# Attention loop: probability transposes moved from the tensor engine to 32×32 vector-engine blocks, with a two-slot `probs_t` and a reordered schedule on three engines

A Trainium2 kernel in raw Bass, reviewed for correctness before it was run.

## The reference

~~~python
import numpy as np
import jax
import jax.numpy as jnp
def _softmax(x, axis=-1):
    return jax.nn.softmax(x, axis=axis)
def _gelu(x):
    return jax.nn.gelu(x, approximate=True)
def _silu(x):
    return jax.nn.silu(x)
def _sigmoid(x):
    return jax.nn.sigmoid(x)
def _layernorm(x, axis=-1, eps=1e-05):
    m = jnp.mean(x, axis=axis, keepdims=True)
    v = jnp.var(x, axis=axis, keepdims=True)
    return (x - m) / jnp.sqrt(v + eps)
def _scatter_add(tgt, idx, src, axis=0):
    return tgt.at[idx].add(src)
def _segment_sum(src, seg, n):
    return jax.ops.segment_sum(src, seg, n)
kernel_name = 'mk_flamingo_gated_d1_seqx_r8_3b58e6'
def setup_inputs(seed: int=0):
    np.random.seed(seed)
    _w = jnp.asarray
    def _rec_inputs():
        import jax
        import jax.numpy as jnp
        _rk = jax.random.key(seed)
        x = 7.22e-05 + 1 * jax.random.normal(jax.random.fold_in(_rk, 1), (8, 128, 512), jnp.float32)
        _lenS = 128 - jax.random.randint(jax.random.fold_in(_rk, 7), (8,), 0, max(1, 128 // 4) + 1, jnp.int32)
        _lenS2 = 128 - jax.random.randint(jax.random.fold_in(_rk, 8), (8,), 0, max(1, 128 // 4) + 1, jnp.int32)
        _ctx_4096P = jax.random.normal(jax.random.fold_in(_rk, 11), (8, 16, 512), jnp.float32)
        _ctx_4096c = jax.random.dirichlet(jax.random.fold_in(_rk, 511), 0.3 * jnp.ones((16,), jnp.float32), (8, 128))
        _ctx_4096t = jnp.einsum('bsk,bkd->bsd', _ctx_4096c, _ctx_4096P)
        _ctx_4096t = _ctx_4096t * jax.lax.rsqrt(jnp.mean(jnp.square(_ctx_4096t)) + 1e-12) * 0.953939
        ctx_4096 = 4.13588e-05 + 0.999923 * (_ctx_4096t + 0.3 * jax.random.normal(jax.random.fold_in(_rk, 611), (8, 128, 512), jnp.float32))
        _validS = jnp.arange(128)[None, :] < _lenS[:, None]
        _validS2 = jnp.arange(128)[None, :] < _lenS2[:, None]
        _causal = jnp.tril(jnp.ones((128, 128), dtype=bool))
        mask_BxSxS2_bk0 = jnp.logical_not(jnp.broadcast_to(_validS2[:, None, :], (8, 128, 128)))
        _g = jax.random.normal(jax.random.fold_in(_rk, 9001), (2, 1), jnp.float32)
        _g = jnp.sign(_g) * jnp.maximum(jnp.abs(_g), 1.0) + (_g == 0) * 1.0
        g_xattn = _g[0]
        g_ffn = _g[1]
        return (x, ctx_4096, mask_BxSxS2_bk0, g_xattn, g_ffn)
    x, ctx_4096, mask_BxSxS2_bk0, g_xattn, g_ffn = _rec_inputs()
    def _L0_xattn_setup():
        import jax, jax.numpy as jnp
        import numpy as np
        B, LQ, LK, D, H, DH = (2, 128, 128, 512, 32, 128)
        EPS = 1e-05
        def _rmsnorm(x, weight):
            var = jnp.mean(jnp.square(x), axis=-1, keepdims=True)
            return x * jax.lax.rsqrt(var + EPS) * weight
        key = jax.random.key(seed)
        ks = jax.random.split(key, 8)
        scale = 0.02
        return {'hidden_states': jax.random.normal(ks[0], (B, LQ, D), jnp.float32), 'key_value_states': jax.random.normal(ks[1], (B, LK, D), jnp.float32), 'attention_mask': jax.random.randint(ks[2], (B, LQ, LK), 0, 2) > 0, 'position_bias': jax.random.normal(ks[3], (H, LQ, LK), jnp.float32), 'ln_weight': jnp.ones((D,), jnp.float32), 'w_q': jax.random.normal(ks[4], (H * DH, D), jnp.float32) * scale, 'w_k': jax.random.normal(ks[5], (H * DH, D), jnp.float32) * scale, 'w_v': jax.random.normal(ks[6], (H * DH, D), jnp.float32) * scale, 'w_out': jax.random.normal(ks[7], (D, H * DH), jnp.float32) * scale}
    _L0_xattn_all = _L0_xattn_setup()
    _L0_xattn_in = {k: v for k, v in _L0_xattn_all.items() if k in ('position_bias', 'ln_weight', 'w_q', 'w_k', 'w_v', 'w_out')}
    del _L0_xattn_all
    def _L0_ffn_setup():
        import jax, jax.numpy as jnp
        import numpy as np
        N_EXPERTS = 28
        TOP_K = 2
        RANK = 8
        LORA_ALPHA = 16
        SCALING = LORA_ALPHA / RANK
        TEMP = 1.0
        key = jax.random.key(seed)
        ks = jax.random.split(key, 5)
        B, S, D_IN, D_OUT = (4, 256, 512, 512)
        x = jax.random.normal(ks[0], (B, S, D_IN), dtype=jnp.float32)
        base_W = jax.random.normal(ks[1], (D_OUT, D_IN), dtype=jnp.float32) * (1.0 / np.sqrt(D_IN))
        gate_W = jax.random.normal(ks[2], (N_EXPERTS, D_IN), dtype=jnp.float32) * (1.0 / np.sqrt(D_IN))
        lora_A = jax.random.normal(ks[3], (N_EXPERTS, RANK, D_IN), dtype=jnp.float32) * (1.0 / np.sqrt(D_IN))
        lora_B = jax.random.normal(ks[4], (N_EXPERTS, D_OUT, RANK), dtype=jnp.float32) * 0.01
        return {'x': x, 'base_W': base_W, 'gate_W': gate_W, 'lora_A': lora_A, 'lora_B': lora_B}
    _L0_ffn_all = _L0_ffn_setup()
    _L0_ffn_in = {k: v for k, v in _L0_ffn_all.items() if k in ('base_W', 'gate_W', 'lora_A', 'lora_B')}
    del _L0_ffn_all
    return {'x': x, 'ctx_4096': ctx_4096, 'mask_BxSxS2_bk0': mask_BxSxS2_bk0, 'g_xattn': g_xattn, 'g_ffn': g_ffn, 'L0_xattn_position_bias': _L0_xattn_in['position_bias'], 'L0_xattn_ln_weight': _L0_xattn_in['ln_weight'], 'L0_xattn_w_q': _L0_xattn_in['w_q'], 'L0_xattn_w_k': _L0_xattn_in['w_k'], 'L0_xattn_w_v': _L0_xattn_in['w_v'], 'L0_xattn_w_out': _L0_xattn_in['w_out'], 'L0_ffn_base_W': _L0_ffn_in['base_W'], 'L0_ffn_gate_W': _L0_ffn_in['gate_W'], 'L0_ffn_lora_A': _L0_ffn_in['lora_A'], 'L0_ffn_lora_B': _L0_ffn_in['lora_B']}
def reference(x, ctx_4096, mask_BxSxS2_bk0, g_xattn, g_ffn, L0_xattn_position_bias, L0_xattn_ln_weight, L0_xattn_w_q, L0_xattn_w_k, L0_xattn_w_v, L0_xattn_w_out, L0_ffn_base_W, L0_ffn_gate_W, L0_ffn_lora_A, L0_ffn_lora_B):
    import jax
    import jax.numpy as jnp
    def _L0_xattn_ref(hidden_states, key_value_states, attention_mask, position_bias, ln_weight, w_q, w_k, w_v, w_out):
        import jax, jax.numpy as jnp
        import numpy as np
        B, LQ, LK, D, H, DH = (2, 128, 128, 512, 32, 128)
        EPS = 1e-05
        def _rmsnorm(x, weight):
            var = jnp.mean(jnp.square(x), axis=-1, keepdims=True)
            return x * jax.lax.rsqrt(var + EPS) * weight
        x = _rmsnorm(hidden_states, ln_weight)
        b, lq, _ = x.shape
        lk = key_value_states.shape[1]
        h_q = (x @ w_q.T).reshape(b, lq, H, DH)
        h_k = (key_value_states @ w_k.T).reshape(b, lk, H, DH)
        h_v = (key_value_states @ w_v.T).reshape(b, lk, H, DH)
        score = jnp.einsum('bqhd,bkhd->bhqk', h_q, h_k)
        score = score + position_bias[None]
        m = attention_mask[:, None]
        score = jnp.where(m, score, -jnp.inf)
        score = jax.nn.softmax(score, axis=-1)
        score = jnp.where(m, score, 0.0)
        attn = jnp.einsum('bhqk,bkhd->bqhd', score, h_v).reshape(b, lq, H * DH)
        out = attn @ w_out.T
        return hidden_states + out
    def _L0_ffn_ref(x, base_W, gate_W, lora_A, lora_B):
        import jax, jax.numpy as jnp
        import numpy as np
        N_EXPERTS = 28
        TOP_K = 2
        RANK = 8
        LORA_ALPHA = 16
        SCALING = LORA_ALPHA / RANK
        TEMP = 1.0
        B, S, D_in = x.shape
        xf = x.reshape(B * S, D_in)
        base = xf @ base_W.T
        logits = xf @ gate_W.T
        top_vals, top_idx = jax.lax.top_k(logits, TOP_K)
        top_probs = jax.nn.softmax(top_vals / TEMP, axis=-1)
        N = xf.shape[0]
        gate_full = jnp.zeros((N, N_EXPERTS), dtype=xf.dtype).at[jnp.arange(N)[:, None], top_idx].add(top_probs)
        h = jnp.einsum('nd,erd->ner', xf, lora_A)
        h = h * (gate_full * SCALING)[:, :, None]
        lora_out = jnp.einsum('ner,eor->no', h, lora_B)
        out = base + lora_out
        return out.reshape(B, S, -1)
    x = x + jnp.tanh(g_xattn[0]) * _L0_xattn_ref(_layernorm(x, axis=-1), ctx_4096, mask_BxSxS2_bk0, L0_xattn_position_bias, L0_xattn_ln_weight, L0_xattn_w_q, L0_xattn_w_k, L0_xattn_w_v, L0_xattn_w_out)
    x = x + jnp.tanh(g_ffn[0]) * _L0_ffn_ref(_layernorm(x, axis=-1), L0_ffn_base_W, L0_ffn_gate_W, L0_ffn_lora_A, L0_ffn_lora_B)
    return x
_drawn_inputs = setup_inputs
def setup_inputs(seed=0):
    import zlib
    import numpy as np
    out = dict(_drawn_inputs(seed))
    spreads = {'L0_xattn_ln_weight': (1.0, 0.562)}
    factors = {'L0_ffn_gate_W': 3.194, 'L0_ffn_lora_A': 3.051, 'L0_ffn_lora_B': 3.097}
    for name, (base, spread) in spreads.items():
        noise = np.random.default_rng([zlib.crc32(name.encode()), seed]).standard_normal(out[name].shape)
        drawn = base * np.exp(spread * noise) if base else spread * noise
        out[name] = jnp.asarray(drawn.astype(out[name].dtype))
    for name, factor in factors.items():
        out[name] = (out[name] * factor).astype(out[name].dtype)
    return out
~~~

## The kernel before

This version passed the check below.

Parts that the change does not touch are left out, as marked.

~~~python
from contextlib import ExitStack
import concourse.bass as bass
from concourse import mybir
F32 = mybir.dt.float32
F32R = mybir.dt.float32r
U8 = mybir.dt.uint8
U32 = mybir.dt.uint32
ALU = mybir.AluOpType
ACT = mybir.ActivationFunctionType
AX = mybir.AxisListType
P = 128
B, S, D = 8, 128, 512
H, DH = 32, 128
E, R, TOP = 28, 8, 2
SCALING = 16 / R
EPS = 1e-5
NEG = -1e30
T = B * S
C = D // P
HP = 2
NPH = H // HP
HALF = T // 2
UNITS = HP * 2
BU = B // 2
QK = 2 * UNITS
VC = B // 2
PROJ = QK + VC
BANKS = 4
WQ, WK, WV, WO = range(4)
WN = C * HP * DH
ER = E * R
ERH = ER // 2
G = B // 2
LG = 256
def build(nc, x, ctx_t, weights, bias, mask, g_x, g_f, ln_w, out):
    ctx = ExitStack()
    with ctx:
        def sb(name, shape, dt=F32):
            return ctx.enter_context(nc.sbuf_tensor(name, shape, dt))
        def sem(name):
            return ctx.enter_context(nc.semaphore(name))
        def bank(name):
            return ctx.enter_context(nc.psum_tensor(name, [P, 512], F32))
        xt_hi, xt_lo = sb("xt_hi", [P, C, T], F32R), sb("xt_lo", [P, C, T], F32R)
        ct_hi, ct_lo = sb("ct_hi", [P, C, T], F32R), sb("ct_lo", [P, C, T], F32R)
        w_hi, w_lo = sb("w_hi", [P, 4, WN], F32R), sb("w_lo", [P, 4, WN], F32R)
        w_raw = sb("w_raw", [P, 4, WN])
        qt, kt = sb("qt", [P, HP, T]), sb("kt", [P, HP, T])
        v_sb = sb("v_sb", [P, B, HP * DH])
        at_hi, at_lo = sb("at_hi", [P, HP, T], F32R), sb("at_lo", [P, HP, T], F32R)
        acc = sb("acc", [P, B, D])
        bias_sb = sb("bias_sb", [P, HP, S])
        comb = sb("comb", [P, HP, B, S])
        mask_u8 = sb("mask_u8", [P, B, S], U8)
        mask_add = sb("mask_add", [P, B, S])
        row_any = sb("row_any", [P, B])
        probs = sb("probs", [P, UNITS, BU, S])
        probs_t = sb("probs_t", [P, BU, S])
        neg_max, row_sum, row_scale = (sb(n, [P, UNITS, BU]) for n in ("neg_max", "row_sum", "row_scale"))
        ident = sb("ident", [P, P])
        lnw = sb("lnw", [P, D])
        gates = sb("gates", [P, 2])
        tanh_g = sb("tanh_g", [P, 2])
        stats = sb("stats", [P, B, 6])
        mean_var = sb("mean_var", [P, B, 2])
        pow_half = sb("pow_half", [P, B])
        var_e, rstd, newton = sb("var_e", [P, B]), sb("rstd", [P, B]), sb("newton", [P, B])
        rms = sb("rms", [P, B])
        shift = sb("shift", [P, B])
        warm = sb("warm", [P, 1])
        expert_id = sb("expert_id", [P, E])
        top_v, top_i, top_f = sb("top_v", [P, B, 8]), sb("top_i", [P, B, 8], U32), sb("top_f", [P, B, 8])
        gap, e_gap, gate1, gate2 = (sb(n, [P, B]) for n in ("gap", "e_gap", "gate1", "gate2"))
        pick1, pick2 = sb("pick1", [P, G, E]), sb("pick2", [P, G, E])
        hg = sb("hg", [P, G, ER])
        hgt_hi, hgt_lo = sb("hgt_hi", [ERH, 2, 2, P], F32R), sb("hgt_lo", [ERH, 2, 2, P], F32R)
        score_ps = [bank(f"score_ps{i}") for i in range(2)]
        turn_ps, pv_ps = bank("turn_ps"), bank("pv_ps")
        proj_ps = [bank(f"proj_ps{i}") for i in range(BANKS)]
        ctx_raw = [t[:, i, :] for t in (qt, kt) for i in range(HP)]
        xn = comb[:, :, :, :].rearrange("p h (a b) s -> p (h a) (b s)", b=D // S)
        xf = v_sb[:, :, :].rearrange("p (i n) d -> p i (n d)", n=2)
        result = probs[:, :, :, :].rearrange("p n b s -> p n (b s)")
        x_again = [w_raw[:, i // 2, (i % 2) * D:(i % 2 + 1) * D] for i in range(6)] + [qt[:, 0, i * D:(i + 1) * D] for i in range(2)]
        base_w = [w[:, 0:2, :].rearrange("p a (c n) -> p (a c) n", n=D) for w in (w_hi, w_lo)]
        lg_w = [w[:, 2, :].rearrange("p (c n) -> p c n", n=LG) for w in (w_hi, w_lo)]
        lb_w = [w[0:ERH, 3, :].rearrange("p (e n) -> p e n", n=D) for w in (w_hi, w_lo)]
        xn_ps = [score_ps[0], score_ps[1], turn_ps, pv_ps]
        at_last = (ct_hi, ct_lo)
        wo_last = (ct_hi[:, HP, :], ct_lo[:, HP, :])
        LAST = NPH - 1
        def half(t):
            return slice(t * HALF, (t + 1) * HALF)
        def lg_ps(i):
            return (turn_ps, pv_ps)[i % G // 2][:, (i % 2) * LG:(i % 2 + 1) * LG]
        hgt_ps = proj_ps[3][0:ERH, :].rearrange("p (i e s) -> p i e s", i=2, e=2)
        x_in = [sem(f"x_in{i}") for i in range(4)]
        ctx_in = [[sem(f"ctx_in{c}_{t}") for c in range(C)] for t in range(2)]
        w_in = [sem(f"w_in{k}") for k in range(4)]
        wk_half_in, wk_half_hi, wk_half_lo = sem("wk_half_in"), sem("wk_half_hi"), sem("wk_half_lo")
        bias_in, mask_in, small_in = sem("bias_in"), sem("mask_in"), sem("small_in")
        x2_in = [sem(f"x2_in{i}") for i in range(B)]
        stored = [sem(f"stored{i}") for i in range(UNITS)]
        w_hi_done = [sem(f"w_hi_done{k}") for k in range(4)]
        w_lo_done = [sem(f"w_lo_done{k}") for k in range(4)]
        ctx_hi_done, ctx_lo_done = sem("ctx_hi_done"), sem("ctx_lo_done")
        ident_zero, ident_done, pow_const, ids_done = sem("ident_zero"), sem("ident_done"), sem("pow_const"), sem("ids_done")
        dve_step = sem("dve_step")
        var_done, rstd0_done = sem("var_done"), sem("rstd0_done")
        xn_done, xt_turned = sem("xn_done"), sem("xt_turned")
        xt_hi_done, xt_lo_done = sem("xt_hi_done"), sem("xt_lo_done")
        acc_done = sem("acc_done")
        mask_done, comb_done, tanh_done = sem("mask_done"), sem("comb_done"), sem("tanh_done")
        proj_done, proj_copied = sem("proj_done"), sem("proj_copied")
        scores_done, biased, max_done = sem("scores_done"), sem("biased"), sem("max_done")
        exp_done, scaled, probs_done = sem("exp_done"), sem("scaled"), sem("probs_done")
        turned, turn_copied = sem("turned"), sem("turn_copied")
        pv_done, at_hi_done, at_split = sem("pv_done"), sem("at_hi_done"), sem("at_split")
        out_done, first_share = sem("out_done"), sem("first_share")
        resid_done, shift_done = sem("resid_done"), sem("shift_done")
# ... lines 121 to 236 left out
        def _(act):
# ... lines 238 to 246 left out
            def v_dst(m):
                return v_sb[:, 2 * m:2 * m + 2, :].rearrange("p b d -> p (b d)")
            def exps(a, u):
                act.wait_ge(max_done, a * UNITS + (u + 1))
                for i in range(BU):
                    e = act.activation(probs[:, u, i, :], probs[:, u, i, :], ACT.Exp,
                                       bias=neg_max[:, u, i:i + 1], accum_out=row_sum[:, u, i:i + 1])
                e.then_inc(exp_done, 1)
            def lead_at(a, u, hi=at_hi):
                act.wait_ge(pv_done, a * UNITS + (u + 1))
                act.activation(hi[:, u % HP, half(u // HP)], pv_ps[:, :], ACT.Copy).then_inc(at_hi_done, 1)
            def lead_xt(i):
                act.wait_ge(xt_turned, i + 1)
                act.activation(xt_hi[:, :, i * P:(i + 1) * P], xn_ps[i % G][:, :].rearrange("p (c s) -> p c s", c=C),
                               ACT.Copy).then_inc(xt_hi_done, 1)
            act.wait_ge(pow_const, 1)
            act.activation(warm[:, :], pow_half[:, 0:1], ACT.Exp)
            def lead_ctx(c, t):
                act.wait_ge(ctx_in[t][c], 16)
                act.activation(ct_hi[:, c, half(t)], ctx_raw[c][:, half(t)], ACT.Copy).then_inc(ctx_hi_done, 1)
            act.wait_ge(wk_half_in, 16)
            act.activation(w_hi[:, WK, 0:WN // 2], w_raw[:, WK, 0:WN // 2], ACT.Copy).then_inc(wk_half_hi, 1)
            lead_ctx(0, 0)
            lead_ctx(1, 0)
            act.wait_ge(w_in[WK], 16)
            act.activation(w_hi[:, WK, WN // 2:WN], w_raw[:, WK, WN // 2:WN], ACT.Copy).then_inc(w_hi_done[WK], 1)
            lead_ctx(2, 0)
            lead_ctx(3, 0)
            for c in range(C):
                lead_ctx(c, 1)
            for m in range(UNITS - 1):
                copy_proj(0, m, m % BANKS, q_or_k(2 * m + 1))
            lead(WV, 0)
            copy_proj(0, UNITS - 1, UNITS - 1, q_or_k(2 * UNITS - 1))
            for m in range(2):
                copy_proj(0, UNITS + m, m, v_dst(m))
            act.wait_ge(small_in, 48)
            act.activation(tanh_g[:, :], gates[:, :], ACT.Tanh).then_inc(tanh_done, 1)
            lead(WQ, 0)
            lead_xt(0)
            lead_xt(1)
            copy_proj(0, UNITS + 2, 2, v_dst(2))
            lead_xt(2)
            lead_xt(3)
            copy_proj(0, UNITS + 3, 0, q_or_k(0))
            for i in range(G, B):
                lead_xt(i)
            for m in range(1, UNITS):
                copy_proj(0, UNITS + 3 + m, m % 3, q_or_k(2 * m))
            lead(WQ, 1)
            copy_proj(0, PROJ - 1, 3, v_dst(3))
            for k in (WK, WV):
                lead(k, 1)
            lead(WO, 0)
            def iteration(p):
                a = p - 1
                def chunk(n):
                    copy_proj(p, n, n % BANKS, q_or_k(n) if n < QK else v_dst(n - QK))
                exps(a, 0)
                chunk(0)
                exps(a, 1)
                chunk(1)
                chunk(2)
                exps(a, 2)
                lead_at(a, 0)
                chunk(3)
                exps(a, 3)
                lead_at(a, 1)
                for n in (4, 5, 6):
                    chunk(n)
                lead_at(a, 2)
                chunk(7)
                lead_at(a, 3)
                if isinstance(p, int):
                    return
                for n in range(QK, PROJ):
                    chunk(n)
                for k in (WQ, WK, WV):
                    lead(k, p + 1)
                act.wait_ge(out_done, p * B)
                lead(WO, p)
            with act.Fori(1, LAST) as p:
                iteration(p)
            iteration(LAST)
            def last_v(m):
                copy_proj(LAST, QK + m, m, v_dst(m))
            lead(WQ, NPH)
            lead(WK, NPH)
            last_v(0)
            exps(LAST, 0)
            last_v(1)
            last_v(2)
            exps(LAST, 1)
            last_v(3)
            lead(WO, LAST, wo_last[0])
            lead_at(LAST, 0, at_last[0])
            exps(LAST, 2)
            lead(WV, NPH)
            lead_at(LAST, 1, at_last[0])
            exps(LAST, 3)
            lead_at(LAST, 2, at_last[0])
            lead_at(LAST, 3, at_last[0])
            def norm_xf(i):
                act.wait_ge(shift_done, i // G + 1)
                if i >= G:
                    act.wait_ge(xf_turned, i - G + 1)
                act.activation(xf[:, i % G, :], acc[:, i, :], ACT.Identity, bias=shift[:, i:i + 1],
                               scale=rstd[:, i:i + 1]).then_inc(xf_done, 1)
            def lead_xf(i):
                act.wait_ge(xf_turned, i + 1)
                act.activation(xt_hi[:, :, i * P:(i + 1) * P], score_ps[i % 2][:, :].rearrange("p (c s) -> p c s", c=C),
                               ACT.Copy).then_inc(xf_hi_done, 1)
            def exp_gap(g):
                act.wait_ge(gap_done, g + 1)
                act.activation(e_gap[:, g * G:(g + 1) * G], gap[:, g * G:(g + 1) * G], ACT.Exp).then_inc(e_gap_done, 1)
            def lead_hg(n):
                act.wait_ge(hg_turned, n + 1)
                if n:
                    act.wait_ge(ffn_done, 2 * n)
                act.activation(hgt_hi[:, :, :, :], hgt_ps, ACT.Copy).then_inc(hg_hi_done, 1)
            for i in range(G):
                norm_xf(i)
            for i in range(G):
                lead_xf(i)
            act.wait_ge(first_share, B)
            lead(WO, NPH)
            for i in range(G, B):
# ... lines 374 to 382 left out
        def _(dve):
# ... lines 384 to 426 left out
                ordered(dve.tensor_tensor(newton[:, at], rstd[:, at], rstd[:, at], ALU.mult))
                ordered(dve.tensor_tensor(newton[:, at], newton[:, at], mean_var[:, at, 1], ALU.mult))
                dve.tensor_scalar(var_e[:, at], newton[:, at], EPS, None, ALU.add).then_inc(var_done, 1)
            def norm_x(g):
                at, tiles = group(g)
                refine(2 * g + 2, rms[:, at], var_e[:, at], newton[:, at])
                if g == 0:
                    dve.wait_ge(small_in, 48)
                def layer(i):
                    dve.tensor_scalar(acc[:, i, :], acc[:, i, :], mean_var[:, i, 0:1], rstd[:, i:i + 1],
                                      ALU.subtract, ALU.mult).then_inc(acc_done, 1)
                layer(tiles[0])
                for i in tiles:
                    if i + 1 in tiles:
                        layer(i + 1)
                    dve.wait_ge(acc_done, i + 1)
                    if g:
                        dve.wait_ge(xt_turned, i - G + 1)
                    dve.scalar_tensor_tensor(out=xn[:, i % G, :], in0=acc[:, i, :], scalar=rms[:, i:i + 1], in1=lnw[:, :],
                                             op0=ALU.mult, op1=ALU.mult).then_inc(xn_done, 1)
            x_stats(0)
            ordered(x_stats(1))
            variances(0)
            x_stats(2)
            rms_variances(0)
            ordered(x_stats(3))
            variances(G)
            norm_x(0)
            rms_variances(1)
            for i in range(G):
                rest_xt(i, xt_hi_done, xt_lo_done, xn_ps)
            norm_x(1)
            dve.wait_ge(mask_in, 16)
            dve.tensor_scalar(mask_add[:, :, :], mask_u8[:, :, :], 1.0, -NEG, ALU.subtract, ALU.mult).then_inc(mask_done, 1)
            for i in range(G, B):
                rest_xt(i, xt_hi_done, xt_lo_done, xn_ps)
            ordered(dve.tensor_reduce(row_any[:, :], mask_u8[:, :, :], AX.X, ALU.max))
            def add_bias(a, u):
                j, t = u % HP, u // HP
                dve.wait_ge(scores_done, a * UNITS + (u + 1))
                dve.wait_ge(comb_done, a * HP + (j + 1))
                dve.tensor_tensor(probs[:, u, :, :], score_ps[u % 2][:, :].rearrange("p (b s) -> p b s", b=BU),
                                  comb[:, j, t * BU:(t + 1) * BU, :], ALU.add).then_inc(biased, 1)
                dve.wait_ge(biased, a * UNITS + (u + 1))
                dve.tensor_reduce(neg_max[:, u, :], probs[:, u, :, :], AX.X, ALU.max, negate=True).then_inc(max_done, 1)
            def normalise(a, u):
                t = u // HP
                dve.wait_ge(exp_done, a * UNITS + (u + 1))
                dve.reciprocal(row_scale[:, u, :], row_sum[:, u, :]).then_inc(scaled, 1)
                dve.wait_ge(scaled, a * (2 * UNITS) + (2 * u + 1))
                dve.tensor_tensor(row_scale[:, u, :], row_scale[:, u, :], row_any[:, t * BU:(t + 1) * BU],
                                  ALU.mult).then_inc(scaled, 1)
                dve.wait_ge(scaled, a * (2 * UNITS) + (2 * u + 2))
                dve.tensor_tensor(probs[:, u, :, :], probs[:, u, :, :],
                                  row_scale[:, u, :].unsqueeze(2).to_broadcast([P, BU, S]), ALU.mult).then_inc(probs_done, 1)
            def copy_turned(a, u):
                dve.wait_ge(turned, a * UNITS + (u + 1))
                dve.tensor_copy(probs_t[:, :, :], turn_ps[:, :].rearrange("p (b s) -> p b s", b=BU)).then_inc(turn_copied, 1)
            def rest_at(a, u, hi=at_hi, lo=at_lo):
                dve.wait_ge(at_hi_done, a * UNITS + (u + 1))
                to = (slice(0, P), u % HP, half(u // HP))
                dve.tensor_tensor(lo[to], pv_ps[:, :], hi[to].bitcast(F32), ALU.subtract).then_inc(at_split, 1)
            def add_out(a, b):
                dve.wait_ge(out_done, a * B + (b + 1))
                dve.tensor_tensor(acc[:, b, :], proj_ps[b % BANKS][:, :], acc[:, b, :], ALU.add).then_inc(acc_done, 1)
            def iteration(a):
                add_bias(a, 0)
                add_bias(a, 1)
                normalise(a, 0)
                normalise(a, 1)
                copy_turned(a, 0)
                add_bias(a, 2)
                rest_at(a, 0)
                copy_turned(a, 1)
                add_bias(a, 3)
                normalise(a, 2)
                rest_at(a, 1)
                normalise(a, 3)
                copy_turned(a, 2)
                rest_at(a, 2)
                copy_turned(a, 3)
                rest_at(a, 3)
                if isinstance(a, int):
                    return
                for b in range(B):
                    add_out(a, b)
            with dve.Fori(0, LAST - 1) as a:
                iteration(a)
            iteration(LAST - 1)
            dve.wait_ge(tanh_done, 1)
            dve.wait_ge(acc_done, B * LAST)
            def residual(i):
                dve.wait_ge(x2_in[i], 16)
                dve.scalar_tensor_tensor(out=acc[:, i, :], in0=acc[:, i, :], scalar=tanh_g[:, 0:1], in1=x_again[i],
                                         op0=ALU.mult, op1=ALU.add).then_inc(resid_done, 1)
            def last_out(i):
                dve.wait_ge(resid_done, i + 1)
                dve.wait_ge(out_done, (LAST - 1) * B + i + 1)
                dve.scalar_tensor_tensor(out=acc[:, i, :], in0=proj_ps[i % BANKS][:, :], scalar=tanh_g[:, 0:1],
                                         in1=acc[:, i, :], op0=ALU.mult, op1=ALU.add).then_inc(acc_done, 1)
            def statistics(i):
                dve.wait_ge(acc_done, B * LAST + i + 1)
                return dve.bn_stats(stats[:, i, :], acc[:, i, :])
            def second_norm(g):
                at = slice(g * G, (g + 1) * G)
                refine(5 + g, rstd[:, at], var_e[:, at], newton[:, at])
                dve.scalar_tensor_tensor(out=shift[:, at], in0=mean_var[:, at, 0], scalar=-1.0, in1=rstd[:, at],
                                         op0=ALU.mult, op1=ALU.mult).then_inc(shift_done, 1)
            def best(g):
                for i in range(g * G, (g + 1) * G):
                    dve.wait_ge(logits_done, i // 2 * 2 + 2)
                    m = dve.max(top_v[:, i, :], lg_ps(i)[:, ER:ER + E])
                ordered(m)
                at = slice(g * G, (g + 1) * G)
                dve.tensor_tensor(gap[:, at], top_v[:, at, 1], top_v[:, at, 0], ALU.subtract).then_inc(gap_done, 1)
                for i in range(g * G, (g + 1) * G):
                    m = dve.max_index(top_i[:, i, :], top_v[:, i, :], lg_ps(i)[:, ER:ER + E])
                ordered(m)
                ordered(dve.tensor_copy(top_f[:, at, :], top_i[:, at, :]))
            def gate(g):
                at = slice(g * G, (g + 1) * G)
                dve.wait_ge(e_gap_done, g + 1)
                ordered(dve.tensor_scalar(gate1[:, at], e_gap[:, at], 1.0, 1.0 / SCALING, ALU.add, ALU.mult))
                ordered(dve.reciprocal(gate1[:, at], gate1[:, at]))
                ordered(dve.tensor_tensor(gate2[:, at], gate1[:, at], e_gap[:, at], ALU.mult))
                for i in range(g * G, (g + 1) * G):
                    dve.tensor_scalar(pick1[:, i % G, :], expert_id[:, :], top_f[:, i, 0:1], gate1[:, i:i + 1], ALU.is_equal, ALU.mult)
                    m = dve.tensor_scalar(pick2[:, i % G, :], expert_id[:, :], top_f[:, i, 1:2], gate2[:, i:i + 1],
                                          ALU.is_equal, ALU.mult)
                ordered(m)
                ordered(dve.tensor_tensor(pick1[:, :, :], pick1[:, :, :], pick2[:, :, :], ALU.add))
                for i in range(g * G, (g + 1) * G):
                    if g:
                        dve.wait_ge(hg_turned, (i - G) // 2 + 1)
                    dve.tensor_tensor(hg[:, i % G, :].rearrange("p (e r) -> p e r", r=R),
                                      lg_ps(i)[:, 0:ER].rearrange("p (e r) -> p e r", r=R),
# ... lines 563 to 580 left out
            add_bias(LAST, 0)
            normalise(LAST, 0)
            add_bias(LAST, 1)
            copy_turned(LAST, 0)
            normalise(LAST, 1)
            residual(0)
            add_bias(LAST, 2)
            last_rest(0)
            copy_turned(LAST, 1)
            normalise(LAST, 2)
            residual(1)
            add_bias(LAST, 3)
            last_rest(1)
            residual(2)
            normalise(LAST, 3)
            copy_turned(LAST, 2)
            residual(3)
            out_and_statistics(0)
            last_rest(2)
            out_and_statistics(1)
            copy_turned(LAST, 3)
            out_and_statistics(2)
            last_rest(3)
# ... lines 604 to 626 left out
            finish(0)
            finish(1)
            rest_hg(1)
            gate(1)
            finish(2)
            finish(3)
            for n in (2, 3):
                rest_hg(n)
                finish(2 * n)
                finish(2 * n + 1)
        @block.tensor
        def _(pe):
            def split_product(o, lhs, rhs, terms, each=None, start=True, stop=True):
                for n in range(terms):
                    if each:
                        each(n)
                    for m, (l, r) in enumerate(((0, 0), (1, 0), (0, 1))):
                        mm = pe.matmul(o, lhs(l, n), rhs(r, n), start=(start and n == 0 and m == 0),
                                       stop=(stop and n == terms - 1 and m == 2))
                return mm
            w2, xt2, ct2, at2 = (w_hi, w_lo), (xt_hi, xt_lo), (ct_hi, ct_lo), (at_hi, at_lo)
            def q_or_k(m, i, each=None):
                u, k, act2 = m // 2, (WQ, WK)[m % 2], (xt2, ct2)[m % 2]
                j = u % HP
                mm = split_product(proj_ps[i][:, :], lambda s, c: w2[s][:, k, c * HP * DH + j * DH:c * HP * DH + (j + 1) * DH],
                                   lambda s, c: act2[s][:, c, half(u // HP)], C, each)
                mm.then_inc(proj_done, 1)
            def v_one(b, i):
                return split_product(proj_ps[i][:, (b % 2) * HP * DH:(b % 2 + 1) * HP * DH],
                                     lambda s, c: ct2[s][:, c, b * P:(b + 1) * P],
                                     lambda s, c: w2[s][:, WV, c * HP * DH:(c + 1) * HP * DH], C)
            def v_pair(m, i):
                v_one(2 * m, i)
                v_one(2 * m + 1, i).then_inc(proj_done, 1)
            def scores(a, u):
                j, t = u % HP, u // HP
                if u >= 2:
                    pe.wait_ge(biased, a * UNITS + (u - 1))
                for i in range(BU):
                    b = t * BU + i
                    mm = pe.matmul(score_ps[u % 2][:, i * S:(i + 1) * S], qt[:, j, b * S:(b + 1) * S], kt[:, j, b * S:(b + 1) * S],
                                   start=True, stop=True)
                mm.then_inc(scores_done, 1)
            def turn(a, u):
                pe.wait_ge(probs_done, a * UNITS + (u + 1))
                for i in range(BU):
                    mm = pe.transpose(turn_ps[:, i * S:(i + 1) * S], probs[:, u, i, :], ident[:, :])
                mm.then_inc(turned, 1)
            def pv(a, u):
                j, t = u % HP, u // HP
                pe.wait_ge(turn_copied, a * UNITS + (u + 1))
                if u:
                    pe.wait_ge(at_split, a * UNITS + u)
                for i in range(BU):
                    b = t * BU + i
                    mm = pe.matmul(pv_ps[:, i * S:(i + 1) * S], v_sb[:, b, j * DH:(j + 1) * DH], probs_t[:, i, :],
                                   start=True, stop=True)
                mm.then_inc(pv_done, 1)
            def out_proj(p, b, opens=False):
                pe.wait_ge(at_split, p * UNITS - (HP if b < BU else 0))
                if b < BANKS:
                    pe.wait_ge(proj_copied, p * PROJ + (QK + b + 1))
                else:
                    pe.wait_ge(acc_done, p * B + (b + 1 - BANKS))
                mm = split_product(proj_ps[b % BANKS][:, :], lambda s, j: at2[s][:, j, b * P:(b + 1) * P],
                                   lambda s, j: w2[s][:, WO, j * D:(j + 1) * D], HP, stop=not opens)
                mm.then_inc(first_share if opens else out_done, 1)
            def last_out(b):
                pe.wait_ge(at_split, NPH * UNITS - (HP if b < BU else 0))
                mm = split_product(proj_ps[b % BANKS][:, :], lambda s, j: at_last[s][:, j, b * P:(b + 1) * P],
                                   lambda s, j: wo_last[s][:, j * D:(j + 1) * D], HP, start=False)
                mm.then_inc(out_done, 1)
            def turn_xn(i):
                pe.wait_ge(xn_done, i + 1)
                if i >= G:
                    pe.wait_ge(xt_lo_done, i - G + 1)
                for c in range(C):
                    mm = pe.transpose(xn_ps[i % G][:, c * P:(c + 1) * P], xn[:, i % G, c * P:(c + 1) * P], ident[:, :])
                mm.then_inc(xt_turned, 1)
            def k_pieces(t):
                def wait(c):
                    if t == 0 and c == 0:
                        pe.wait_ge(wk_half_lo, 1)
                    if t == 0 and c == 2:
                        pe.wait_ge(w_lo_done[WK], 1)
                    pe.wait_ge(ctx_lo_done, t * C + c + 1)
                return wait
            for m in range(UNITS):
                q_or_k(2 * m + 1, m, k_pieces(m // HP) if m % HP == 0 else None)
            pe.wait_ge(ident_done, 1)
            pe.wait_ge(w_lo_done[WV], 1)
            for m in range(3):
                pe.wait_ge(proj_copied, m + 1)
                v_one(2 * m, m)
                if m == 2:
                    turn_xn(0)
                    turn_xn(1)
                v_one(2 * m + 1, m).then_inc(proj_done, 1)
            turn_xn(2)
            turn_xn(3)
            pe.wait_ge(proj_copied, UNITS)
            v_one(6, 3)
            pe.wait_ge(w_lo_done[WQ], 1)
            pe.wait_ge(xt_lo_done, G)
            pe.wait_ge(proj_copied, UNITS + 1)
            q_or_k(0, 0)
            turn_xn(4)
            turn_xn(5)
            def turn_rows(c):
                if c == 2:
                    turn_xn(6)
                    turn_xn(7)
            pe.wait_ge(proj_copied, UNITS + 2)
            q_or_k(2, 1, turn_rows)
            pe.wait_ge(proj_copied, UNITS + 3)
            pe.wait_ge(xt_lo_done, B)
            q_or_k(4, 2)
            pe.wait_ge(proj_copied, UNITS + 4)
            q_or_k(6, 0)
            v_one(7, 3).then_inc(proj_done, 1)
            def iteration(p):
                a = p - 1
                def chunk(n):
                    if n < BANKS:
                        pe.wait_ge(acc_done, (p - 1) * B + (B - BANKS + n + 1))
                    else:
                        pe.wait_ge(proj_copied, p * PROJ + (n - BANKS + 1))
                    if n == 0:
                        pe.wait_ge(w_lo_done[WQ], p + 1)
                    if n == 1:
                        pe.wait_ge(w_lo_done[WK], p + 1)
                    if n == QK:
                        pe.wait_ge(w_lo_done[WV], p + 1)
                    return q_or_k(n, n % BANKS) if n < QK else v_pair(n - QK, n % BANKS)
                pe.wait_ge(proj_copied, p * PROJ - 1)
                scores(a, 0)
                scores(a, 1)
                for n in (0, 1, 2):
                    chunk(n)
                pe.wait_ge(proj_copied, p * PROJ)
                turn(a, 0)
                scores(a, 2)
                chunk(3)
                pv(a, 0)
                turn(a, 1)
                scores(a, 3)
                chunk(4)
                pv(a, 1)
                chunk(5)
                turn(a, 2)
                chunk(6)
                pv(a, 2)
                turn(a, 3)
                chunk(7)
                pv(a, 3)
                if isinstance(p, int):
                    return chunk
                for n in range(QK, PROJ):
                    chunk(n)
                pe.wait_ge(w_lo_done[WO], p)
                for b in range(B):
                    out_proj(p, b)
            with pe.Fori(1, LAST) as p:
                iteration(p)
            chunk = iteration(LAST)
            chunk(QK)
            pe.wait_ge(proj_copied, LAST * PROJ + QK)
            scores(LAST, 0)
            chunk(QK + 1)
            scores(LAST, 1)
            chunk(QK + 2)
            turn(LAST, 0)
            chunk(QK + 3)
            scores(LAST, 2)
            pe.wait_ge(proj_copied, NPH * PROJ)
            pv(LAST, 0)
            pe.wait_ge(w_lo_done[WO], LAST)
            out_proj(LAST, 0, True)
            turn(LAST, 1)
            out_proj(LAST, 1, True)
            scores(LAST, 3)
            pv(LAST, 1)
            out_proj(LAST, 2, True)
            out_proj(LAST, 3, True)
            turn(LAST, 2)
            pe.wait_ge(w_lo_done[WO], NPH)
            last_out(0)
            pv(LAST, 2)
            last_out(1)
            turn(LAST, 3)
            last_out(2)
            pv(LAST, 3)
            last_out(3)
            for b in range(BANKS, B):
                out_proj(LAST, b, True)
            def turn_xf(i):
                pe.wait_ge(xf_done, i + 1)
                if i >= 2:
                    pe.wait_ge(xf_lo_done, i - 1)
                for c in range(C):
                    mm = pe.transpose(score_ps[i % 2][:, c * P:(c + 1) * P], xf[:, i % G, c * P:(c + 1) * P], ident[:, :])
                mm.then_inc(xf_turned, 1)
            def rows(i):
                return lambda s, c: xt2[s][:, c, i * P:(i + 1) * P]
            def logits(i):
                pe.wait_ge(xf_lo_done, i + 1)
                if i >= G:
                    pe.wait_ge(hg_done, G)
# ... lines 835 to 847 left out
            def turn_hg(n):
# ... lines 849 to 851 left out
                for i in range(2):
                    for e in range(2):
                        mm = pe.transpose(hgt_ps[:, i, e, :], hg[:, (2 * n + i) % G, e * ERH:(e + 1) * ERH], ident[:, :])
                mm.then_inc(hg_turned, 1)
            def lora(i):
                pe.wait_ge(hg_lo_done, i // 2 + 1)
                o = proj_ps[i % 3][:, :]
                for e in range(2):
                    for m, (l, r) in enumerate(((0, 0), (1, 0), (0, 1))):
                        mm = pe.matmul(o, (hgt_hi, hgt_lo)[l][:, i % 2, e, :], lb_w[r][:, e, :], start=False, stop=(e == 1 and m == 2))
                mm.then_inc(ffn_done, 1)
            last_out(4)
            turn_xf(0)
# ... lines 865 to 899 left out
def kernel(**inputs):
# ... lines 901 to 904 left out
    def by_phase(w):
        return w.reshape(NPH, HP, DH, C, P).transpose(0, 4, 3, 1, 2).reshape(NPH, P, WN)
    weights = np.zeros((NPH + 1, 4, P, WN), np.float32)
    for k, name in ((WQ, "w_q"), (WK, "w_k"), (WV, "w_v")):
        weights[:NPH, k] = by_phase(a["L0_xattn_" + name])
    weights[:NPH, WO] = a["L0_xattn_w_out"].reshape(D, NPH, HP, DH).transpose(1, 3, 2, 0).reshape(NPH, P, HP * D)
    base = a["L0_ffn_base_W"].T.reshape(C, P, D).transpose(1, 0, 2).reshape(P, 2, WN)
    weights[NPH, 0:2] = base.transpose(1, 0, 2)
# ... lines 913 to 927 left out
    args = [nc.dram_tensor("in_" + n, v.shape, mybir.dt.from_np(v.dtype), kind="ExternalInput").ap() for n, v in arrays.items()]
    out = nc.dram_tensor("out", (B, S, D), F32, kind="ExternalOutput").ap()
# ... lines 930 to 933 left out
~~~

## The change

In the phase loop the transpose of the softmax probabilities leaves the PE and PSUM path. The vector engine transposes 32×32 blocks straight from `probs` into `probs_t`, sixteen instructions per unit, each covering four batches. `probs_t` gets two slots so that one unit can be turned while the PE still reads the other. The PE, ACT and DVE programs are reordered to issue scores earlier, and the final phase keeps the PE transpose through `turn_ps`.

~~~diff
--- before.py
+++ after.py
@@ -28,8 +28,9 @@
 BANKS = 4
 WQ, WK, WV, WO = range(4)
 WN = C * HP * DH
 ER = E * R
+Q32 = 32
 ERH = ER // 2
 G = B // 2
 LG = 256
 def build(nc, x, ctx_t, weights, bias, mask, g_x, g_f, ln_w, out):
@@ -54,9 +55,9 @@
         mask_u8 = sb("mask_u8", [P, B, S], U8)
         mask_add = sb("mask_add", [P, B, S])
         row_any = sb("row_any", [P, B])
         probs = sb("probs", [P, UNITS, BU, S])
-        probs_t = sb("probs_t", [P, BU, S])
+        probs_t = sb("probs_t", [P, 2, BU, S])
         neg_max, row_sum, row_scale = (sb(n, [P, UNITS, BU]) for n in ("neg_max", "row_sum", "row_scale"))
         ident = sb("ident", [P, P])
         lnw = sb("lnw", [P, D])
         gates = sb("gates", [P, 2])
@@ -310,12 +311,13 @@
                 exps(a, 2)
                 lead_at(a, 0)
                 chunk(3)
                 exps(a, 3)
+                chunk(4)
                 lead_at(a, 1)
-                for n in (4, 5, 6):
-                    chunk(n)
+                chunk(5)
                 lead_at(a, 2)
+                chunk(6)
                 chunk(7)
                 lead_at(a, 3)
                 if isinstance(p, int):
                     return
@@ -478,11 +480,19 @@
                                   ALU.mult).then_inc(scaled, 1)
                 dve.wait_ge(scaled, a * (2 * UNITS) + (2 * u + 2))
                 dve.tensor_tensor(probs[:, u, :, :], probs[:, u, :, :],
                                   row_scale[:, u, :].unsqueeze(2).to_broadcast([P, BU, S]), ALU.mult).then_inc(probs_done, 1)
+            def turn_probs(a, u):
+                dve.wait_ge(probs_done, a * UNITS + (u + 1))
+                if u >= 2:
+                    dve.wait_ge(pv_done, a * UNITS + (u - 1))
+                for q in range(0, S, Q32):
+                    for k in range(0, S, Q32):
+                        tr = dve.transpose(probs_t[k:k + Q32, u % 2, :, q:q + Q32], probs[q:q + Q32, u, :, k:k + Q32])
+                tr.then_inc(turn_copied, 1)
             def copy_turned(a, u):
-                dve.wait_ge(turned, a * UNITS + (u + 1))
-                dve.tensor_copy(probs_t[:, :, :], turn_ps[:, :].rearrange("p (b s) -> p b s", b=BU)).then_inc(turn_copied, 1)
+                dve.wait_ge(turned, u + 1)
+                dve.tensor_copy(probs_t[:, u % 2, :, :], turn_ps[:, :].rearrange("p (b s) -> p b s", b=BU)).then_inc(turn_copied, 1)
             def rest_at(a, u, hi=at_hi, lo=at_lo):
                 dve.wait_ge(at_hi_done, a * UNITS + (u + 1))
                 to = (slice(0, P), u % HP, half(u // HP))
                 dve.tensor_tensor(lo[to], pv_ps[:, :], hi[to].bitcast(F32), ALU.subtract).then_inc(at_split, 1)
@@ -492,20 +502,20 @@
             def iteration(a):
                 add_bias(a, 0)
                 add_bias(a, 1)
                 normalise(a, 0)
+                turn_probs(a, 0)
                 normalise(a, 1)
-                copy_turned(a, 0)
                 add_bias(a, 2)
+                turn_probs(a, 1)
+                normalise(a, 2)
                 rest_at(a, 0)
-                copy_turned(a, 1)
                 add_bias(a, 3)
-                normalise(a, 2)
+                turn_probs(a, 2)
                 rest_at(a, 1)
                 normalise(a, 3)
-                copy_turned(a, 2)
+                turn_probs(a, 3)
                 rest_at(a, 2)
-                copy_turned(a, 3)
                 rest_at(a, 3)
                 if isinstance(a, int):
                     return
                 for b in range(B):
@@ -678,9 +688,9 @@
                 if u:
                     pe.wait_ge(at_split, a * UNITS + u)
                 for i in range(BU):
                     b = t * BU + i
-                    mm = pe.matmul(pv_ps[:, i * S:(i + 1) * S], v_sb[:, b, j * DH:(j + 1) * DH], probs_t[:, i, :],
+                    mm = pe.matmul(pv_ps[:, i * S:(i + 1) * S], v_sb[:, b, j * DH:(j + 1) * DH], probs_t[:, u % 2, i, :],
                                    start=True, stop=True)
                 mm.then_inc(pv_done, 1)
             def out_proj(p, b, opens=False):
                 pe.wait_ge(at_split, p * UNITS - (HP if b < BU else 0))
@@ -760,24 +770,21 @@
                     return q_or_k(n, n % BANKS) if n < QK else v_pair(n - QK, n % BANKS)
                 pe.wait_ge(proj_copied, p * PROJ - 1)
                 scores(a, 0)
                 scores(a, 1)
-                for n in (0, 1, 2):
-                    chunk(n)
+                chunk(0)
+                chunk(1)
+                scores(a, 2)
+                chunk(2)
+                scores(a, 3)
                 pe.wait_ge(proj_copied, p * PROJ)
-                turn(a, 0)
-                scores(a, 2)
+                pv(a, 0)
                 chunk(3)
-                pv(a, 0)
-                turn(a, 1)
-                scores(a, 3)
                 chunk(4)
                 pv(a, 1)
                 chunk(5)
-                turn(a, 2)
+                pv(a, 2)
                 chunk(6)
-                pv(a, 2)
-                turn(a, 3)
                 chunk(7)
                 pv(a, 3)
                 if isinstance(p, int):
                     return chunk
~~~

## The check

The check is the build for the chip, then a run in the instruction-level simulator with its race detector on. The run must end, and the outputs must be finite and agree with the reference within bounds. The ways it can end:

A. it passes
B. a data race: two accesses to the same memory (SBUF, PSUM or DRAM) that nothing orders, a PSUM bank conflict among them
C. a semaphore race: a wait that different increments can meet, or an increment or clear that is not ordered with a wait and can change what the wait sees
D. deadlock or hang: instructions wait on each other for ever, whether the build finds the cycle, the simulator stops, or the run times out
E. NaN or inf turns up in an output or on the way
F. wrong values: finite, but they differ from the reference by more than the check allows
G. a read of memory that was never written or still holds another tile's data, or an access out of bounds
H. the build refuses the kernel: no space, an operand or instruction that the hardware rules do not allow, or a check of the builder such as low-precision accumulation
I. the chip stops the program with an error

## The review, before the run

**Block transpose.** `dve.transpose(probs_t[k:k + Q32, u % 2, :, q:q + Q32], probs[q:q + Q32, u, :, k:k + Q32])` has shape [32, 4, 32] on both sides. The Trainium skill's VectorE page says DVE transposes each 32×32 block independently. The stream is therefore four blocks, one per batch, giving `probs_t[k, i, q] = probs[q, i, k]`. The sixteen (q, k) pairs cover all 128×128 positions, so nothing is left unwritten. Start partitions are 0/32/64/96, and each instruction has a single SBUF input. Values are moved unchanged. The builder's acceptance of a 3-D operand with different input and output quadrants is the least trusted point.

**`probs` RAW and WAR.**
- `turn_probs` waits on `probs_done` at `a * UNITS + (u + 1)`, so the same-engine read follows the completed multiply.
- The next overwrite is `add_bias(a+1, u)`, which waits on `scores_done`. PE issues those scores after `pv(a, 3)`, which waited on `turn_copied` = 4a+4.

**`probs_t` slots.**
- For u = 2 and 3, `dve.wait_ge(pv_done, a * UNITS + (u - 1))` means 4a+1 and 4a+2, exactly `pv(a, 0)` and `pv(a, 1)`.
- For u = 0 and 1, the earlier `rest_at(a-1, 3)` waited on `at_hi_done` = 4a. ACT raised that only after `pv_done` = 4a.
- In the last phase, `copy_turned(LAST, 2)` waits on `turned` ≥ 3. PE issues `turn(LAST, 2)` after `pv(LAST, 0)`. Unit 3 follows `pv(LAST, 1)` likewise.
- Writers and `pv` both index `u % 2`.

**`turned`.** All four loop calls of `turn` are gone, so only the last phase increments it, from 1 to 4. `dve.wait_ge(turned, u + 1)` matches. `turn` still waits on `probs_done` at 60+u+1, and `normalise` still increments it every phase. `turn_copied` still rises by four per phase, once per unit, on the last of sixteen in-order instructions.

**Deadlock trace, one trip.**
- PE runs scores 0 and 1, then chunks 0 and 1. Scores 2 needs `biased` 4a+1 and scores 3 needs 4a+2, the first two DVE steps.
- `pv(a, 0)` needs `turn_copied` 4a+1, which depends on `exps(a, 0)`.
- ACT `exps(a, 2)` needs `add_bias(a, 2)`, which needs `exps(a, 1)` and scores 2. Both come earlier.
- ACT `exps(a, 3)` needs `add_bias(a, 3)`, which sits behind `rest_at(a, 0)`. That needs `lead_at(a, 0)`, already issued on ACT.
- `turn_probs(a, 2)` needs `pv(a, 0)`. `pv(a, 2)` needs `rest_at(a, 1)`, which needs `lead_at(a, 1)`, now after `chunk(4)`. PE issues chunk 4 before `pv(a, 1)`, so the orders agree.
- Chunks 5, 6 and 7 need copies 1, 2 and 3, all earlier on ACT. `lead_at(a, 3)` closes the reordered part of ACT's trip. No cycle appears.

**Counts.** Each engine's reordered list still has chunks 0 to 7 in order. `scores`, `pv`, `normalise`, `rest_at` and `lead_at` each occur for u = 0 to 3.

**PSUM.**
- `score_ps[u % 2]` is guarded by `biased`. Across trips, `add_bias(a, 3)` precedes `turn_probs(a, 3)`, and PE waited on the latter.
- `pv_ps` is guarded by `at_split`. For u = 0 the guard is `xt_lo_done` ≥ B in the first trip, `out_proj` in the loop after that, and `turn_copied` at the start of the last phase.
- `turn_ps` was last read in the prologue, which PE closed with `xt_lo_done` ≥ B.

**`qt`, `kt`, `v_sb`.** All scores now precede chunk 3, so a copy of chunk n still follows scores n//2 through `proj_done`. The V chunks remain after `pv(a, 3)`.

**SBUF.** The extra slot adds 2 KiB. The listed tensors total about 211,500 bytes per partition, against about 212,992 after the 16 KiB descriptor scratch given on the skill's SBUF page. It is tight, but fits with alignment padding included.

**Left-out code.** A wait on the old cumulative `turned` there would hang. The visible protocol gives no other engine a reason for one, because DVE's copy was its consumer.

A 0.88, B 0.03, C 0.01, D 0.02, E 0.005, F 0.015, G 0.005, H 0.03, I 0.005.

Forecast: A

## The result

The version passed the check.

## Which parts matter

Each of these was run through the same check:

- the change without its part at lines 58 to 58 (from `probs_t = sb("probs_t", [P, BU, S])`) of the kernel before: was refused by the build ("IndexError: too many indices for AP: access pattern is 3-dimensional, but 4 were indexed /   line 384, in build: @block.vector /   line 524, in _: iteration(a)")

## Why

The version passed, race detector included. What follows is traced in the code. The single run with a part left out decides little: it shows that the four-dimensional `probs_t` and its indexing must change together. The run stopped with "IndexError: too many indices for AP: access pattern is 3-dimensional, but 4 were indexed" before any ordering was tested.

**Two slots of `probs_t`.** DVE writes slot `u % 2` and `pv` reads slot `u % 2`. For u = 2 and 3, `dve.wait_ge(pv_done, a * UNITS + (u - 1))` means 4a+1 and 4a+2, so `pv(a, 0)` and `pv(a, 1)` have finished with those slots. For u = 0 and 1, DVE has already passed `rest_at(a-1, 3)`. That waits on `at_hi_done` = 4a, which ACT raises only after `pv_done` = 4a. DVE's order gives the same proof a second time: `rest_at(a, 0)` stands before `turn_probs(a, 2)` and `rest_at(a, 1)` before `turn_probs(a, 3)`, and each waits on an `at_hi_done` that ACT raises only after the matching `pv`. Writing `u - 2` would ask for only 4a at u = 2, yet `rest_at(a, 0)` would still cover slot 0 (not run).

**The last phase shares the slots.** `copy_turned(LAST, 2)` needs `turned` ≥ 3, and PE issues `turn(LAST, 2)` after `pv(LAST, 0)` and `pv(LAST, 1)`. Unit 3 follows the same way. The loop no longer calls `turn`, so the count ends at 4 and `dve.wait_ge(turned, u + 1)` fits. The old expression asks for at least 61 with a = 15 and would never be met (not run).

**`turn_copied`.** Sixteen transposes carry one increment, on the last. That gives one per unit and four per phase, as `pv` and the last phase count. The block loops swap q and k between the two operands and cover all 128×128 positions. Swapping only the start indices without the in-block transpose, or the reverse, would give wrong values (not run).

**Order across engines.** On DVE, `add_bias(a, 3)` stands before `rest_at(a, 1)`. On ACT, `exps(a, 3)` stands before `lead_at(a, 1)`. If DVE had `rest_at(a, 1)` first, it would wait on `at_hi_done` from `lead_at(a, 1)`. ACT would be held earlier, in `exps(a, 3)`, by a `max_done` that only the later `add_bias(a, 3)` raises: a deadlock (not run). ACT's new `chunk(4)` before `lead_at(a, 1)` agrees with PE, where `chunk(4)` precedes `pv(a, 1)`.

**The moved PE wait.** `pe.wait_ge(proj_copied, p * PROJ)` now stands after `scores(a, 3)`, still ahead of `pv(a, 0)` and `chunk(3)`. It guards `v_sb`. In trip p = 1 it also guards `proj_ps[3]`: `chunk(3)` itself asks only for `acc_done` ≥ 8, met by the first norm. The value 12 covers `copy_proj(0, PROJ - 1, 3, v_dst(3))`. It may not be the only order there: `chunk(1)` waits for `w_lo_done[WK]` ≥ 2, and ACT runs `lead(WK, 1)` after that copy. The code that raises `w_lo_done` is left out, so the printed code does not settle that second order.

**Inputs overwritten.** All four scores precede `chunk(3)` on PE, and chunks 0 to 2 replace only units 0 and 1, whose scores come first. `probs` is safe because scores of the next phase follow `pv(a, 3)`, which waited for `turn_copied` = 4a+4.

**Space.** The listed tensors add up to 211,492 bytes per partition. The Trainium skill's SBUF page gives about 208 KiB usable (212,992). A third slot of 2,048 bytes would exceed that figure (not run).

No run isolates the necessity of any single wait or of the new instruction order. Nor does any run show what the change does to the speed.

## On a chip

The pass rests on the simulator's version of a float32 DVE transpose that takes a [32, 4, 32] operand and writes its block to another quadrant. The skill's VectorE page gives 32×32 blocks and a bf16 timing, but says nothing of float32 or of a change of quadrant, so that behaviour is open for a run on a chip.

## The review in hindsight

The forecast was right. The steps that decided it were the slot counts ("means 4a+1 and 4a+2, exactly `pv(a, 0)` and `pv(a, 1)`"), the new total of `turned` in the last phase, and a cross-engine trace that found the orders of `chunk(4)` and `lead_at(a, 1)` in agreement. Its space estimate of about 211,500 bytes also holds when the tensors are added up.

It has one real gap. The change moved `pe.wait_ge(proj_copied, p * PROJ)`, and the review never checked where it landed. For `v_sb` it says only "The V chunks remain after `pv(a, 3)`", which covers the later overwrite but not the earlier write. The wait before `pv(a, 0)` covers that write, and in the first trip the same wait protects `proj_ps[3]` from `chunk(3)`. Both hold in the code.

## What to carry to other kernels

When a producer moves to another engine, recount every semaphore it used to raise, above all in peeled phases that keep the old path: a cumulative wait there must shrink with the increments. When a buffer gets a second slot, work out for each unit which reader last held the slot and which wait proves that it has finished, across the loop edge too. When instruction lists are reordered, check that each moved wait still stands before everything it guarded, including buffers it guards only in the first trip.
